# A change to a kernel

A Trainium2 kernel in raw Bass. Each change is traced through the code before it is run; then its result is given, and at the end why.

## The inputs

The reference program's inputs, by name, type and shape:

~~~text
r_bottom_mlp_out: float32 [2048, 128]
ids: int32 [2048, 27]
tbl_0: float32 [1000, 128]
tbl_1: float32 [12500, 128]
tbl_2: float32 [1000, 128]
tbl_3: float32 [1000, 128]
tbl_4: float32 [125000, 128]
tbl_5: float32 [1000, 128]
tbl_6: float32 [1250, 128]
tbl_7: float32 [1250, 128]
tbl_8: float32 [1000, 128]
tbl_9: float32 [1250, 128]
tbl_10: float32 [1000, 128]
tbl_11: float32 [12500, 128]
tbl_12: float32 [1000, 128]
tbl_13: float32 [12500, 128]
tbl_14: float32 [1000, 128]
tbl_15: float32 [1250, 128]
tbl_16: float32 [1250, 128]
tbl_17: float32 [1000, 128]
tbl_18: float32 [1000, 128]
tbl_19: float32 [12500, 128]
tbl_20: float32 [1250, 128]
tbl_21: float32 [1250, 128]
tbl_22: float32 [1250, 128]
tbl_23: float32 [12500, 128]
tbl_24: float32 [1000, 128]
tbl_25: float32 [1250, 128]
tbl_26: float32 [1000, 128]
W_top1: float32 [607, 512]
b_top1: float32 [512]
W_top2: float32 [512, 256]
b_top2: float32 [256]
W_top3: float32 [256, 1]
~~~

## The kernel

This version passes the check below. Parts that the changes do not touch are left out, as marked.

~~~python
import concourse.bass as bass
from concourse import mybir
from contextlib import ExitStack
BATCH, FEATURES, D = 2048, 27, 128
SMALL_VOCAB = 1000
ONEHOT_TABLES = 12
BLOCK, HALF, TILE = 512, 256, 128
BLOCKS, HALVES, TILES = BATCH // BLOCK, BATCH // HALF, BLOCK // TILE
FIRST, LAST, END = 0, BLOCKS - 1, HALVES - 1
PAD = 32
GROUP = 4
J = HALF // GROUP
PG = FEATURES - 1
PAIRS = FEATURES * PG // 2
CHUNK_AT = (0, 120, 231, 351)
CHUNKS = tuple(b - a for a, b in zip(CHUNK_AT, CHUNK_AT[1:]))
CHUNK = max(CHUNKS)
H1, H2 = 512, 256
HIGH, LOW = 0, 1
def is_at(i, h):
    return isinstance(i, int) and i == h
def slots(vocabs):
    onehot = [f for f in range(FEATURES) if vocabs[f] == SMALL_VOCAB][:ONEHOT_TABLES]
    gathered = [f for f in range(FEATURES) if f not in onehot]
    return gathered, onehot
def pair_rows(order):
    rows = []
    for f in range(1, FEATURES):
        for g in range(f):
            a, b = max(order[f], order[g]), min(order[f], order[g])
            rows.append(D + a * (a - 1) // 2 + b)
    return rows
def pair_reads():
    reads = []
    for n in range(PG):
        at = n * (n + 1) // 2
        c = [at < edge for edge in CHUNK_AT[1:]].index(True)
        cuts = (0, 16, n + 1) if n + 1 in (17, 19, 23) else (0, n + 1)
        for a, b in zip(cuts, cuts[1:]):
            reads.append((n, c, at - CHUNK_AT[c] + a, a, b))
    return reads
def dlrm_tower(nc, bottom, ids, ids_onehot, tables, w_bottom_a, w_pairs, w_bottom_b, b1, w2, b2, w3, scratch, out):
    fp32, fp32r, i32 = mybir.dt.float32, mybir.dt.float32r, mybir.dt.int32
    ALU = mybir.AluOpType
    ACT = mybir.ActivationFunctionType
    gathered, onehot = slots([t.shape[0] for t in tables])
    NG, NO = len(gathered), len(onehot)
    VB = 8
    VP = SMALL_VOCAB // VB
    VP_A = VP // 16 * 16
    FQ = 4
    TQ = (NG + FQ - 1) // FQ
    ID_SLOTS = 3
    HOT_SLOTS = 4
    PIECES = 4
    PIECE = BLOCK // PIECES
    PER_SLOT = NO // ID_SLOTS
    assert TQ == 4 and VP <= 128 and NO == 12
    HOTS = NO * VB
    HOTS_INSIDE = HOTS - NO
# ... lines 61 to 68 left out
    BUILDS = len(plan)
    BUILD_BANKS, GRAM_BANKS = 2, 4
    banks = [use[1] % BUILD_BANKS if use[0] == "hot" else
             BUILD_BANKS + use[2] % GRAM_BANKS if use[1] < 3 else (use[2] + NO) % BUILD_BANKS for use in plan]
    def bank_slots(u):
        return range(u * FQ, min((u + 1) * FQ, NG))
    def nth(*use):
        return plan.index(use)
    def used_count(i, a):
        return HOTS_INSIDE * i + a - a // VB + 1
    JT = TILE // GROUP
    DUO = GROUP // 2
    STRIP = DUO * PAD
    GB = JT // 4
    TILE_GRAMS = 2
    GRAMS = TILE_GRAMS * TILES
    GM = STRIP + DUO * FEATURES - 1
    EB = JT // 2
    GR = (GROUP - 1) * PAD + PG
    RB = 4
    RG = (PG + RB - 1) // RB
    M1, M2 = H1 // 128, H2 // 128
    reads = pair_reads()
    READS = len(reads)
    CHUNK_READS = [len([r for r in reads if r[1] == c]) for c in range(3)]
    DENSE = M1 + M2 + 1
    TAIL = RG + 3
    ctx = ExitStack()
    with ctx:
        def sb(name, shape, dt):
            return ctx.enter_context(nc.sbuf_tensor(name, shape, dt))
        def sem(name):
            return ctx.enter_context(nc.semaphore(name))
        def here():
            return (nc.sbuf_base + 31) // 32 * 32
        def over(name, shape, dt, at):
            return nc.alloc_sbuf_tensor_at(name, shape, dt, offset=at)
        WORD = 4
        embT_at = here()
# ... lines 108 to 110 left out
        raw = [over(f"raw{q}", [128, VB * D], fp32, table_at + (2 * q + LOW) * VB * D * WORD) for q in range(NO)]
        hot_at = here()
        hot = sb("hot", [128, HOT_SLOTS, BLOCK], fp32r)
        botT_at = here()
        botT = sb("botT", [128, 2, HALF], fp32r)
        bot = over("bot", [128, HALF], fp32, botT_at + LOW * HALF * WORD)
        pairT_at = here()
        pairT = sb("pairT", [CHUNK, 2, 3, HALF], fp32r)
        pairX = over("pairX", [CHUNK, 3, HALF], fp32, pairT_at + LOW * 3 * HALF * WORD)
        h2 = over("h2", [128, M2, HALF], fp32, pairT_at)
        h1_at = here()
        h1 = sb("h1", [128, M1, HALF], fp32)
        y = over("y", [1, HALF], fp32, h1_at)
        gram_at = here()
        gram = sb("gram", [GM, DUO, PG, JT], fp32)
        gram_end = over("gram_end", [GR, PG, J], fp32, gram_at)
        w1b_more = over("w1b_more", [128, H1], fp32, gram_at)
        w1p_at = here()
        w1p = sb("w1p", [CHUNK, 2, 3, H1], fp32r)
        w1p_raw = over("w1p_raw", [CHUNK, 3, H1], fp32, w1p_at + LOW * 3 * H1 * WORD)
        w1b_at = here()
        w1b = sb("w1b", [128, 2, H1], fp32r)
        w1b_raw = over("w1b_raw", [128, H1], fp32, w1b_at + LOW * H1 * WORD)
        w2s = sb("w2s", [128, M1, H2], fp32)
        w3s = sb("w3s", [128, M2], fp32)
        b1s = sb("b1s", [128, M1], fp32)
# ... lines 137 to 140 left out
        vocab_i = sb("vocab_i", [128, 1], i32)
        vocab = sb("vocab", [128, 1], fp32)
        ident = sb("ident", [128, 128], fp32)
        end_botT = over("end_botT", [128, 2, HALF], fp32r, hot_at)
        end_bot = over("end_bot", [128, HALF], fp32, hot_at + LOW * HALF * WORD)
        KIB = 1024
        packed = over("packed", [J, GROUP, PAIRS], fp32, embT_at)
        end_pairT = over("end_pairT", [CHUNK, 2, 3, HALF], fp32r, embT_at + 6 * KIB)
        end_h1 = over("end_h1", [128, M1, HALF], fp32, embT_at + 12 * KIB)
        end_h2 = over("end_h2", [128, M2, HALF], fp32, embT_at + 16 * KIB)
        end_y = over("end_y", [1, HALF], fp32, embT_at + 18 * KIB)
        ps_build = [ctx.enter_context(nc.psum_tensor(f"ps_build{i}", [128, 512], fp32)) for i in range(BUILD_BANKS)]
        ps_gram = [ctx.enter_context(nc.psum_tensor(f"ps_gram{i}", [128, 1024], fp32)) for i in range(2)]
        ps_dense = [ctx.enter_context(nc.psum_tensor(f"ps_dense{i}", [128, 512], fp32)) for i in range(2)]
        consts_made = sem("consts_made")
        weights_in = sem("weights_in")
# ... lines 157 to 160 left out
        bot_in = sem("bot_in")
        gram_out = sem("gram_out")
        pairs_in = [sem(f"pairs_in{c}") for c in range(3)]
        table_high = sem("table_high")
        table_low = sem("table_low")
        w1b_added = sem("w1b_added")
        weights_high = sem("weights_high")
        weights_low = sem("weights_low")
        loads_begun = sem("loads_begun")
        gathers_begun = sem("gathers_begun")
        gather_sent = sem("gather_sent")
# ... lines 172 to 176 left out
        gram_dve = sem("gram_dve")
        gram_act = sem("gram_act")
        densed = sem("densed")
        bot_high = sem("bot_high")
        bot_low = sem("bot_low")
        pair_high = sem("pair_high")
        pair_low = sem("pair_low")
        h1_made = sem("h1_made")
        dense_act = sem("dense_act")
        end_bot_in = sem("end_bot_in")
        end_bot_high = sem("end_bot_high")
        end_bot_low = sem("end_bot_low")
        end_densed = sem("end_densed")
        end_pair_high = sem("end_pair_high")
        end_pair_low = sem("end_pair_low")
        end_h1_made = sem("end_h1_made")
        end_act = sem("end_act")
        pack_dve = sem("pack_dve")
# ... lines 195 to 198 left out
        WEIGHT_LOADS = 7
        TILE_OUT = 16 * GROUP
        def gram_piece(b):
            src = gram_banks[b][0:GM, 0:GB * DUO * PG].rearrange("p (g c) -> p c g", g=GB)
            return gram.rearrange("p k n j -> p (k n) j")[:, :, b * GB:(b + 1) * GB], src
        def end_piece(t, b):
            src = gram_banks[2 * t + b][0:GR, 0:EB * PG].rearrange("p (g n) -> p n g", n=PG)
            return gram_end[:, :, t * JT + b * EB:t * JT + (b + 1) * EB], src
        gram_banks = [b[:, h * 512:(h + 1) * 512] for b in ps_gram for h in (0, 1)]
        end_ring = gram_banks + ps_build
        def build_at(s):
            return (ps_build + gram_banks)[banks[s]]
        def dense_at(w):
            return ps_dense[w % 2]
        def end_at(w):
            return end_ring[w % len(end_ring)]
        def pack_pieces(u):
            for n in range(u * RB, min((u + 1) * RB, PG)):
                f = n + 1
                at = f * (f - 1) // 2
                src = end_at(u)[0:J, (n % RB) * 128:(n % RB + 1) * 128]
                yield packed[0:J, :, at:at + f], src.rearrange("p (k g) -> p k g", k=GROUP)[:, :, 0:f]
        block = ctx.enter_context(nc.Block())
        @block.sync
        def _(sp):
            def load_idx(s, t0, t1):
                src = ids.rearrange("(t p) f -> p t f", p=TILE)
                sp.dma_start(idx[:, t0:t1, :], src[:, t0:t1, :]).then_inc(idx_in[s], 16)
            def load_ids(n):
                src = ids_onehot[n:n + 1, 0:BLOCK]
                sp.dma_start(id_raw[:, n % ID_SLOTS, :], src.broadcast_to([128, BLOCK])).then_inc(id_in[n % ID_SLOTS], 16)
            def load_id_piece(i, n, p):
                if p == 0:
                    ids_free(i, n)
                src = ids_onehot[n:n + 1, i * BLOCK + p * PIECE:i * BLOCK + (p + 1) * PIECE]
                dst = id_raw[:, n % ID_SLOTS, p * PIECE:(p + 1) * PIECE]
                sp.dma_start(dst, src.broadcast_to([128, PIECE])).then_inc(id_in[n % ID_SLOTS], 16)
            def pace(i, g):
                if g < (TILES - 1) * NG or i < LAST:
                    sp.wait_ge(gather_sent, NG * (TILES * i + 1) + g + 1)
            def load_table(q):
                src = tables[onehot[q]].rearrange("(p v) d -> p (v d)", v=VB)
                sp.dma_start(raw[q][0:VP_A, :], src[0:VP_A, :]).then_inc(raw_in[q], 16)
                sp.dma_start(raw[q][VP_A:VP, :], src[VP_A:VP, :]).then_inc(raw_in[q], 16)
            def ids_free(i, n):
                h, m = (i, n - ID_SLOTS) if n >= ID_SLOTS else (i - 1, [m for m in range(NO) if m % ID_SLOTS == n][-1])
                sp.wait_ge(hot_made, HOTS * h + VB * (m + 1))
                sp.sem_inc(loads_begun, 1)
            def dense_free(h):
                if not is_at(h, 0):
                    sp.wait_ge(densed, DENSE * (h - 1) + M1)
            def load_bottom(h, at):
                dense_free(h)
                sp.sem_inc(loads_begun, 1)
                sp.dma_start(bot[:, :], bottom[:, bass.ds(at, HALF)]).then_inc(bot_in, 16)
            def write_gram(i, t):
                sp.wait_ge(gram_dve, GRAMS * i + TILE_GRAMS * (t + 1))
                sp.wait_ge(gram_act, GRAMS * i + TILE_GRAMS * (t + 1))
                sp.sem_inc(loads_begun, 1)
                for k in range(GROUP):
                    row = k // DUO * STRIP + k % DUO * FEATURES
                    src = gram[row:row + PG, k % DUO, :, :].rearrange("p n j -> p (n j)")
                    sp.dma_start(scratch[t * GROUP + k, :, :, :].rearrange("r n j -> r (n j)"), src).then_inc(gram_out, 16)
            def pairs_written(i, half):
                sp.wait_ge(gram_out, TILE_OUT * (TILES * i + 2 * half + 2))
                sp.sem_inc(loads_begun, 1)
            def read_pairs(half, s):
                src = scratch[half * 2 * GROUP:(half + 1) * 2 * GROUP, :, :, :].rearrange("g r n j -> r g n j")
                n, c, p, a, b = reads[s]
                sp.dma_start(pairX[p:p + b - a, c, :].rearrange("p (g j) -> p g j", j=JT),
                             src[a:b, :, n, :]).then_inc(pairs_in[c], 16)
            def store(h, at, src=y):
                sp.wait_ge(dense_act, (M2 + 1) * (h + 1))
                sp.sem_inc(loads_begun, 1)
                sp.dma_start(out[bass.ds(at, HALF), :].rearrange("b o -> o b"), src[:, :]).then_inc(out_done, 16)
            def one_block(i, at, more=True):
                a, b = 2 * i - 2, 2 * i - 1
                later = [(n, p) for n in range(ID_SLOTS, NO) for p in range(PIECES)]
                load_bottom(a, at - BLOCK)
                pairs_written(i - 1, 0)
                for s in range(READS):
                    pace(i, 7 * s // 8)
                    read_pairs(0, s)
                    load_id_piece(i, *later[s])
                for n, p in later[READS:]:
                    load_id_piece(i, n, p)
                load_bottom(b, at - HALF)
                pairs_written(i - 1, 1)
                for s in range(READS):
                    pace(i, 34 + 4 * s // 7)
                    read_pairs(1, s)
                store(a, at - BLOCK)
                for t in range(TILES if more else 2):
                    write_gram(i, t)
                    if more and t < ID_SLOTS:
                        for p in range(PIECES):
                            load_id_piece(i + 1, t, p)
# ... lines 296 to 331 left out
        def _(pool):
            nc.gpsimd.iota(vocab_i[:, :], pattern=[[1, 1]], base=0, channel_multiplier=VB).then_inc(consts_made, 1)
            nc.gpsimd.memset(ident[:, :], 0.0).then_inc(consts_made, 1)
            pool.wait_ge(consts_made, 2)
            nc.gpsimd.affine_select(out=ident[:, :], in_=ident[:, :], compare_op=ALU.not_equal, fill=1.0, base=0,
                                    pattern=[[-1, 128]], channel_multiplier=1).then_inc(consts_made, 1)
            def gather(i, t):
                for u in range(TQ):
                    h, before = (i, t - 2) if t >= 2 else (i - 1, t + 2)
                    if h >= 0:
                        pool.wait_ge(built, BUILDS * h + nth("rows", before, u) + 1)
                    pool.sem_inc(gathers_begun, 1)
                    for s in bank_slots(u):
                        f = gathered[s]
                        nc.gpsimd.indirect_dma_start(
                            rows[:, t % 2, s * D:(s + 1) * D], None, tables[f],
                            bass.IndirectOffsetOnAxis(idx[:, TILES * i + t, f:f + 1], 0)).then_inc(rows_in[t % 2][u], 16)
                        pool.sem_inc(gather_sent, 1)
            pool.wait_ge(idx_in[0], 16)
            gather(0, 0)
            pool.wait_ge(idx_in[1], 16)
            for t in range(1, TILES):
                gather(0, t)
            for i in range(1, BLOCKS):
                for t in range(TILES):
                    gather(i, t)
        @block.vector
        def _(dve):
            def low_part(dst, whole, high):
                return nc.vector.tensor_tensor(dst, whole, high.bitcast(fp32), ALU.subtract)
            def split_table(q):
                dve.wait_ge(table_high, q + 1)
                low_part(table[0:VP, q, LOW, :], raw[q][0:VP, :], table[0:VP, q, HIGH, :]).then_inc(table_low, 1)
            def make_hot(i, a):
                n, v = a // VB, a % VB
                s = n % ID_SLOTS
                shifted = id_raw[0:VP, s, :].bitcast(fp32)
                if v == 0:
                    use = n // ID_SLOTS + 1
                    dve.wait_ge(id_in[s], 16 * (use if i == FIRST else PER_SLOT + PIECES * (PER_SLOT * (i - 1) + use)))
                    nc.vector.tensor_scalar(shifted, id_raw[0:VP, s, :], vocab[0:VP, 0:1], None,
                                            ALU.subtract).then_inc(id_shifted, 1)
                    dve.wait_ge(id_shifted, NO * i + n + 1)
                if a >= HOT_SLOTS or not is_at(i, FIRST):
                    h, used = (i, a - HOT_SLOTS) if a >= HOT_SLOTS else (i - 1, a - HOT_SLOTS + HOTS)
                    if used % VB == VB - 1:
                        dve.wait_ge(built, BUILDS * h + nth("hot", used // VB) + 1)
                    else:
                        dve.wait_ge(hot_used, used_count(h, used))
                nc.vector.tensor_scalar(hot[0:VP, a % HOT_SLOTS, :], shifted, float(v), None,
                                        ALU.is_equal).then_inc(hot_made, 1)
            def empty_gram(i, t):
                if not (is_at(i, FIRST) and t == 0):
                    dve.wait_ge(gram_out, TILE_OUT * (TILES * i + t))
                for n in range(2):
                    dve.wait_ge(grammed[0], GRAMS * i + TILE_GRAMS * t + n + 1)
                    nc.vector.tensor_copy(*gram_piece(2 * n + 0)).then_inc(gram_dve, 1)
            def empty_end(t):
                if t == 0:
                    dve.wait_ge(gram_out, TILE_OUT * (TILES * LAST + 2))
                dve.wait_ge(grammed[0], GRAMS * LAST + 2 * TILE_GRAMS + t + 1)
                nc.vector.tensor_copy(*end_piece(t, 0)).then_inc(gram_dve, 1)
            def bottom_low(h):
                dve.wait_ge(bot_high, h + 1)
                low_part(botT[:, LOW, :], bot[:, :], botT[:, HIGH, :]).then_inc(bot_low, 1)
            def pairs_low(h):
                for c in range(3):
                    n = CHUNKS[c]
                    dve.wait_ge(pair_high, 3 * h + c + 1)
                    low_part(pairT[0:n, LOW, c, :], pairX[0:n, c, :], pairT[0:n, HIGH, c, :]).then_inc(pair_low, 1)
            def split_weights():
                dve.wait_ge(weights_in, 16 * WEIGHT_LOADS)
                nc.vector.tensor_tensor(w1b_raw[:, :], w1b_raw[:, :], w1b_more[:, :], ALU.add).then_inc(w1b_added, 1)
                dve.wait_ge(weights_high, 1)
                low_part(w1p[:, LOW, :, :], w1p_raw[:, :, :], w1p[:, HIGH, :, :]).then_inc(weights_low, 1)
                dve.wait_ge(weights_high, 2)
                low_part(w1b[:, LOW, :], w1b_raw[:, :], w1b[:, HIGH, :]).then_inc(weights_low, 1)
            def grams(i):
                empty_gram(i, 0)
                if i > FIRST:
                    bottom_low(2 * i - 1)
                    pairs_low(2 * i - 1)
                empty_gram(i, 1)
                make_hot(i + 1, 0)
                make_hot(i + 1, 1)
                empty_gram(i, 2)
                make_hot(i + 1, 2)
                make_hot(i + 1, 3)
                empty_gram(i, 3)
            def hots(i):
                for a in range(HOT_SLOTS, HOTS):
                    make_hot(i, a)
                    if a == VB * 9 - 1:
                        bottom_low(2 * i - 2)
                        pairs_low(2 * i - 2)
            dve.wait_ge(consts_made, 1)
            nc.vector.tensor_copy(vocab[:, :], vocab_i[:, :]).then_inc(dve_step, 1)
            dve.wait_ge(dve_step, 1)
            split_table(0)
            for n in range(NO):
                for v in range(VB):
                    make_hot(FIRST, n * VB + v)
                    if v == 3 and n + 1 < NO:
                        split_table(n + 1)
            split_weights()
            grams(FIRST)
            for i in range(1, LAST):
                hots(i)
                grams(i)
            hots(LAST)
            empty_gram(LAST, 0)
            bottom_low(2 * LAST - 1)
            pairs_low(2 * LAST - 1)
            empty_gram(LAST, 1)
            empty_end(0)
            dve.wait_ge(end_bot_high, 1)
            low_part(end_botT[:, LOW, :], end_bot[:, :], end_botT[:, HIGH, :]).then_inc(end_bot_low, 1)
            empty_end(1)
            for u in range(0, RG, 2):
                dve.wait_ge(end_densed, u + 1)
                for dst, src in pack_pieces(u):
                    last = nc.vector.tensor_copy(dst, src)
                last.then_inc(pack_dve, 1)
            for c in range(3):
                n = CHUNKS[c]
                dve.wait_ge(end_pair_high, c + 1)
                low_part(end_pairT[0:n, LOW, c, :], end_at(RG + c)[0:n, 0:HALF],
                         end_pairT[0:n, HIGH, c, :]).then_inc(end_pair_low, 1)
            bottom_low(END - 1)
            pairs_low(END - 1)
        @block.scalar
        def _(act):
            def load_weights():
                for dst, src in ((w1b_raw[:, :], w_bottom_a), (w1b_more[:, :], w_bottom_b),
                                 (w1p_raw[:, :, :], w_pairs.rearrange("(c p) h -> p c h", c=3)),
                                 (w2s[:, :, :], w2.rearrange("(c p) h -> p c h", p=128)),
                                 (w3s[:, :], w3), (b1s[:, :], b1), (b2s[:, :], b2)):
                    act.dma_start(dst, src).then_inc(weights_in, 16)
            def split_table(q):
                act.wait_ge(raw_in[q], 32)
                nc.scalar.copy(table[0:VP, q, HIGH, :], raw[q][0:VP, :]).then_inc(table_high, 1)
            def split_weights():
                act.wait_ge(weights_in, 16 * WEIGHT_LOADS)
                nc.scalar.copy(w1p[:, HIGH, :, :], w1p_raw[:, :, :]).then_inc(weights_high, 1)
                act.wait_ge(w1b_added, 1)
                nc.scalar.copy(w1b[:, HIGH, :], w1b_raw[:, :]).then_inc(weights_high, 1)
            def emb_hot(i, n):
                s = nth("hot", n)
                act.wait_ge(built, BUILDS * i + s + 1)
                nc.scalar.copy(embT[:, :, NG + n], build_at(s)[:, :]).then_inc(emb_done, 1)
            def emb_rows(i, t, u):
                s = nth("rows", t, u)
                n = len(bank_slots(u))
                act.wait_ge(built, BUILDS * i + s + 1)
                src = build_at(s)[:, 0:n * 128].rearrange("p (f b) -> p b f", f=n)
                nc.scalar.copy(embT[:, t * TILE:(t + 1) * TILE, u * FQ:u * FQ + n], src).then_inc(emb_done, 1)
            def empty_gram(i, t):
                if not (is_at(i, FIRST) and t == 0):
                    act.wait_ge(gram_out, TILE_OUT * (TILES * i + t))
                for n in range(2):
                    act.wait_ge(grammed[1], GRAMS * i + TILE_GRAMS * t + n + 1)
                    nc.scalar.copy(*gram_piece(2 * n + 1)).then_inc(gram_act, 1)
            def empty_end(t):
                if t == 0:
                    act.wait_ge(gram_out, TILE_OUT * (TILES * LAST + 2))
                act.wait_ge(grammed[1], GRAMS * LAST + 2 * TILE_GRAMS + t + 1)
                nc.scalar.copy(*end_piece(t, 1)).then_inc(gram_act, 1)
            def bottom_high(h):
                act.wait_ge(bot_in, 16 * (h + 1))
                nc.scalar.copy(botT[:, HIGH, :], bot[:, :]).then_inc(bot_high, 1)
            def pairs_high(h):
                for c in range(3):
                    n = CHUNKS[c]
                    act.wait_ge(pairs_in[c], 16 * CHUNK_READS[c] * (h + 1))
                    nc.scalar.copy(pairT[0:n, HIGH, c, :], pairX[0:n, c, :]).then_inc(pair_high, 1)
            def layer1(h, m):
                if m == 0 and not is_at(h, 0):
                    act.wait_ge(out_done, 16 * h)
                act.wait_ge(densed, DENSE * h + m + 1)
                nc.scalar.activation(h1[:, m, :], dense_at(m)[:, 0:HALF], ACT.Relu,
                                     bias=b1s[:, m:m + 1]).then_inc(h1_made, 1)
            def layer2(h, m):
                act.wait_ge(densed, DENSE * h + M1 + m + 1)
                nc.scalar.activation(h2[:, m, :], dense_at(M1 + m)[:, 0:HALF], ACT.Relu,
                                     bias=b2s[:, m:m + 1]).then_inc(dense_act, 1)
            def layer3(h):
                act.wait_ge(densed, DENSE * h + DENSE)
                bank = dense_at(M1 + M2)[0:1, 0:HALF]
                nc.scalar.copy(y[:, :].rearrange("p (t j k) -> p t k j", t=2, k=GROUP),
                               bank.rearrange("p (t k j) -> p t k j", t=2, k=GROUP)).then_inc(dense_act, 1)
            def one_block(i, dense):
                for use in order:
                    if use[0] == "hot":
                        emb_hot(i, use[1])
                        if is_at(i, FIRST):
                            if use[1] + 2 < NO:
                                split_table(use[1] + 2)
                            if use[1] == NO - 4:
                                load_weights()
                            if use[1] == NO - 1:
                                split_weights()
                    elif use[0] == "rows":
                        emb_rows(i, use[1], use[2])
                        if dense and use[1:] in ((1, 1), (3, 2)):
                            h = 2 * i - 2 + use[1] // 2
                            bottom_high(h)
                            pairs_high(h)
                    elif use[0] == "gram":
                        if is_at(i, LAST) and use[1] >= 2:
                            empty_end(use[1] - 2)
                        else:
                            empty_gram(i, use[1])
                    elif dense:
                        h = 2 * i - 2 + use[1]
                        if use[0] == "one":
                            layer1(h, 2 * use[2])
                            layer1(h, 2 * use[2] + 1)
                        elif use[0] == "two":
                            for m in range(M2):
                                layer2(h, m)
                        else:
                            layer3(h)
                    if is_at(i, LAST) and use == ("one", 1, 1):
                        act.wait_ge(end_bot_in, 16)
                        nc.scalar.copy(end_botT[:, HIGH, :], end_bot[:, :]).then_inc(end_bot_high, 1)
            split_table(0)
            split_table(1)
            one_block(FIRST, False)
# ... lines 560 to 562 left out
            for u in range(1, RG, 2):
                act.wait_ge(end_densed, u + 1)
                for dst, src in pack_pieces(u):
                    last = nc.scalar.copy(dst, src)
                last.then_inc(pack_act, 1)
            for c in range(3):
                n = CHUNKS[c]
                act.wait_ge(end_densed, RG + c + 1)
                nc.scalar.copy(end_pairT[0:n, HIGH, c, :], end_at(RG + c)[0:n, 0:HALF]).then_inc(end_pair_high, 1)
            bottom_high(END - 1)
            pairs_high(END - 1)
            for m in range(M1):
                act.wait_ge(end_densed, TAIL + m + 1)
                nc.scalar.activation(end_h1[:, m, :], end_at(TAIL + m)[:, 0:HALF], ACT.Relu,
                                     bias=b1s[:, m:m + 1]).then_inc(end_h1_made, 1)
            for m in range(M1):
                layer1(END - 1, m)
            for m in range(M2):
                act.wait_ge(end_densed, TAIL + M1 + m + 1)
                nc.scalar.activation(end_h2[:, m, :], end_at(TAIL + M1 + m)[:, 0:HALF], ACT.Relu,
                                     bias=b2s[:, m:m + 1]).then_inc(end_act, 1)
# ... lines 584 to 590 left out
        def _(pe):
            def build_bank(i, s):
                same = [n for n in range(BUILDS) if banks[n] == banks[s]]
                if s > same[0]:
                    pe.wait_ge(emb_done, BUILDS * i + same[same.index(s) - 1] + 1)
                elif not is_at(i, FIRST):
                    pe.wait_ge(emb_done, BUILDS * (i - 1) + same[-1] + 1)
                    if banks[s] >= BUILD_BANKS:
                        pe.wait_ge(gram_dve, GRAMS * i)
                        pe.wait_ge(gram_act, GRAMS * i)
                return build_at(s)
            def dense_bank(h, w):
                if w < 2:
                    if not is_at(h, 0):
                        pe.wait_ge(dense_act, (M2 + 1) * h - w)
                elif w < 2 + M1:
                    pe.wait_ge(h1_made, M1 * h + w - 1)
                else:
                    pe.wait_ge(dense_act, (M2 + 1) * h + 1)
                return dense_at(w)
            def end_bank(w):
                freed = w - len(end_ring)
                if 0 <= freed < RG:
                    pe.wait_ge(pack_act if freed % 2 else pack_dve, freed // 2 + 1)
                elif RG <= freed < TAIL:
                    pe.wait_ge(end_pair_low, freed - RG + 1)
                elif freed >= TAIL:
                    pe.wait_ge(end_h1_made, freed - TAIL + 1)
                return end_at(w)
            def onehot_unit(i, n):
                bank = build_bank(i, nth("hot", n))
                if is_at(i, FIRST):
                    pe.wait_ge(table_low, n + 1)
                for v in range(VB):
                    a = n * VB + v
                    pe.wait_ge(hot_made, HOTS * i + a + 1)
                    for bits in (HIGH, LOW):
                        last = nc.tensor.matmul(bank[:, :], table[0:VP, n, bits, v * D:(v + 1) * D],
                                                hot[0:VP, a % HOT_SLOTS, :],
                                                start=(v == bits == 0), stop=(v == VB - 1 and bits == LOW))
                    last.then_inc(built if v == VB - 1 else hot_used, 1)
            def transpose_rows(i, t, u):
                bank = build_bank(i, nth("rows", t, u))
                pe.wait_ge(rows_in[t % 2][u], 16 * len(bank_slots(u)) * (2 * i + t // 2 + 1))
                for f, s in enumerate(bank_slots(u)):
                    last = nc.tensor.transpose(bank[:, f * 128:(f + 1) * 128], rows[:, t % 2, s * D:(s + 1) * D], ident[:, :])
                last.then_inc(built, 1)
            def built_before(i, t):
                pe.wait_ge(emb_done, BUILDS * i + (BUILDS if t == 3 else BUILDS - TQ))
# ... lines 640 to 653 left out
            def end_products(t):
                built_before(LAST, t + 2)
                if t == 0:
                    pe.wait_ge(gram_dve, GRAMS * LAST + 2 * TILE_GRAMS)
                    pe.wait_ge(gram_act, GRAMS * LAST + 2 * TILE_GRAMS)
                for b in range(2):
                    for g in range(EB):
                        for k in range(GROUP):
                            x = embT[:, (t + 2) * TILE + (b * EB + g) * GROUP + k, :]
                            last = nc.tensor.matmul(gram_banks[2 * t + b][PAD * k:PAD * k + PG, g * PG:(g + 1) * PG],
                                                    x[:, 0:PG], x[:, 1:FEATURES], start=True, stop=True,
                                                    tile_position=(0, PAD * k))
                    last.then_inc(grammed[b], 1)
            def split_product(bank, w, x, first=False, end=False):
                for m, (a, b) in enumerate(((HIGH, HIGH), (HIGH, LOW), (LOW, HIGH))):
                    last = nc.tensor.matmul(bank, w(a), x(b), start=(first and m == 0), stop=(end and m == 2))
                return last
            def bottom_step(bank, x, m):
                split_product(bank, lambda a: w1b[:, a, m * 128:(m + 1) * 128], lambda b: x[:, b, :], first=True)
            def pairs_step(bank, x, m, c):
                n = CHUNKS[c]
                return split_product(bank, lambda a: w1p[0:n, a, c, m * 128:(m + 1) * 128], lambda b: x[0:n, b, c, :],
                                     end=(c == 2))
            def layer1(h, m):
                bank = dense_bank(h, m)[:, 0:HALF]
                if m == 0:
                    pe.wait_ge(bot_low, h + 1)
                if m == 0 and is_at(h, 0):
                    pe.wait_ge(weights_low, 2)
                bottom_step(bank, botT, m)
                for c in range(3):
                    if m == 0:
                        pe.wait_ge(pair_low, 3 * h + c + 1)
                    last = pairs_step(bank, pairT, m, c)
                last.then_inc(densed, 1)
            def layer2(h, m):
                bank = dense_bank(h, M1 + m)
                for c in range(M1):
                    if m == 0:
                        pe.wait_ge(h1_made, M1 * h + c + 1)
                    last = nc.tensor.matmul(bank[:, 0:HALF], w2s[:, c, m * 128:(m + 1) * 128], h1[:, c, :],
                                            start=(c == 0), stop=(c == M1 - 1))
                last.then_inc(densed, 1)
            def layer3(h):
                bank = dense_bank(h, M1 + M2)
                for c in range(M2):
                    pe.wait_ge(dense_act, (M2 + 1) * h + c + 1)
                    last = nc.tensor.matmul(bank[0:1, 0:HALF], w3s[:, c:c + 1], h2[:, c, :],
                                            start=(c == 0), stop=(c == M2 - 1))
                last.then_inc(densed, 1)
            def relayout():
                pe.wait_ge(gram_dve, GRAMS * LAST + 2 * TILE_GRAMS + 2)
                pe.wait_ge(gram_act, GRAMS * LAST + 2 * TILE_GRAMS + 2)
                for u in range(RG):
                    bank = end_bank(u)
                    for n in range(u * RB, min((u + 1) * RB, PG)):
                        last = nc.tensor.transpose(bank[0:J, (n % RB) * 128:(n % RB) * 128 + GR], gram_end[0:GR, n, :],
                                                   ident[0:GR, 0:GR])
                    last.then_inc(end_densed, 1)
            def pairs_back():
                pe.wait_ge(pack_dve, (RG + 1) // 2)
                pe.wait_ge(pack_act, RG // 2)
                for c in range(3):
                    bank = end_bank(RG + c)
                    for k in range(GROUP):
                        last = nc.tensor.transpose(bank[0:CHUNKS[c], k * J:(k + 1) * J],
                                                   packed[0:J, k, CHUNK_AT[c]:CHUNK_AT[c + 1]], ident[0:J, 0:J])
                    last.then_inc(end_densed, 1)
            def end_layer1():
                pe.wait_ge(end_bot_low, 1)
                for m in range(M1):
                    bottom_step(end_bank(TAIL + m)[:, 0:HALF], end_botT, m)
                for m in range(M1):
                    for c in range(3):
                        if m == 0:
                            pe.wait_ge(end_pair_low, c + 1)
                        last = pairs_step(end_at(TAIL + m)[:, 0:HALF], end_pairT, m, c)
                    last.then_inc(end_densed, 1)
            def end_layer2():
                for m in range(M2):
                    bank = end_bank(TAIL + M1 + m)
                    for c in range(M1):
                        if m == 0:
                            pe.wait_ge(end_h1_made, c + 1)
                        last = nc.tensor.matmul(bank[:, 0:HALF], w2s[:, c, m * 128:(m + 1) * 128], end_h1[:, c, :],
                                                start=(c == 0), stop=(c == M1 - 1))
                    last.then_inc(end_densed, 1)
            def end_layer3():
                bank = end_bank(TAIL + M1 + M2)
                for c in range(M2):
                    pe.wait_ge(end_act, c + 1)
                    last = nc.tensor.matmul(bank[0:1, 0:HALF], w3s[:, c:c + 1], end_h2[:, c, :],
                                            start=(c == 0), stop=(c == M2 - 1))
                last.then_inc(end_densed, 1)
            def one_block(i, dense):
                for use in order:
                    if use[0] == "hot":
                        onehot_unit(i, use[1])
                    elif use[0] == "rows":
                        transpose_rows(i, use[1], use[2])
                    elif use[0] == "gram":
                        if is_at(i, LAST) and use[1] >= 2:
                            end_products(use[1] - 2)
                        else:
                            pair_products(i, use[1])
                    elif dense:
                        h = 2 * i - 2 + use[1]
                        if use[0] == "one":
                            layer1(h, 2 * use[2])
                            layer1(h, 2 * use[2] + 1)
                        elif use[0] == "two":
                            for m in range(M2):
                                layer2(h, m)
                        else:
                            layer3(h)
# ... lines 769 to 787 left out
def kernel(**inputs):
# ... lines 789 to 800 left out
    w_pairs = _np.zeros((3, CHUNK, H1), w1.dtype)
# ... lines 802 to 816 left out
    def operand(name, a):
        a = _np.ascontiguousarray(a)
        arrays[name + "_dram"] = a
        return nc.dram_tensor(name + "_dram", a.shape, _mybir.dt.from_np(a.dtype), kind="ExternalInput").ap()
# ... lines 821 to 823 left out
    args["scratch"] = nc.dram_tensor("gram_dram", (TILES * GROUP, PG, PG, TILE // GROUP), _mybir.dt.float32, kind="Internal").ap()
    args["out"] = nc.dram_tensor("y_dram", (BATCH, 1), _mybir.dt.float32, kind="ExternalOutput").ap()
# ... lines 826 to 829 left out
~~~

## The check

Each version is built for the chip and then run in the instruction-level simulator with its race detector on. The run must end, and the outputs must be finite and agree with the reference within bounds. A version can fail by a data race, a semaphore race, a deadlock, NaN or inf, wrong values, a read of memory that it has not written, or a refusal by the build. The simulator fills memory that was never written with NaN and refuses most reads of bytes that still belong to an earlier tile.

## Change 1, to the kernel above

~~~diff
--- before.py
+++ after.py
@@ -111,13 +111,9 @@
         raw = [over(f"raw{q}", [128, VB * D], fp32, table_at + (2 * q + LOW) * VB * D * WORD) for q in range(NO)]
         hot_at = here()
         hot = sb("hot", [128, HOT_SLOTS, BLOCK], fp32r)
-        botT_at = here()
-        botT = sb("botT", [128, 2, HALF], fp32r)
-        bot = over("bot", [128, HALF], fp32, botT_at + LOW * HALF * WORD)
-        pairT_at = here()
-        pairT = sb("pairT", [CHUNK, 2, 3, HALF], fp32r)
-        pairX = over("pairX", [CHUNK, 3, HALF], fp32, pairT_at + LOW * 3 * HALF * WORD)
-        h2 = over("h2", [128, M2, HALF], fp32, pairT_at)
+        bot = sb("bot", [128, HALF], fp32)
+        pairT = sb("pairT", [CHUNK, 3, HALF], fp32)
+        h2 = sb("h2", [128, M2, HALF], fp32)
         h1_at = here()
         h1 = sb("h1", [128, M1, HALF], fp32)
         y = over("y", [1, HALF], fp32, h1_at)
@@ -125,12 +121,8 @@
         gram = sb("gram", [GM, DUO, PG, JT], fp32)
         gram_end = over("gram_end", [GR, PG, J], fp32, gram_at)
         w1b_more = over("w1b_more", [128, H1], fp32, gram_at)
-        w1p_at = here()
-        w1p = sb("w1p", [CHUNK, 2, 3, H1], fp32r)
-        w1p_raw = over("w1p_raw", [CHUNK, 3, H1], fp32, w1p_at + LOW * 3 * H1 * WORD)
-        w1b_at = here()
-        w1b = sb("w1b", [128, 2, H1], fp32r)
-        w1b_raw = over("w1b_raw", [128, H1], fp32, w1b_at + LOW * H1 * WORD)
+        w1p = sb("w1p", [CHUNK, 3, H1], fp32)
+        w1b = sb("w1b", [128, H1], fp32)
         w2s = sb("w2s", [128, M1, H2], fp32)
         w3s = sb("w3s", [128, M2], fp32)
         b1s = sb("b1s", [128, M1], fp32)
@@ -141,11 +133,10 @@
         vocab_i = sb("vocab_i", [128, 1], i32)
         vocab = sb("vocab", [128, 1], fp32)
         ident = sb("ident", [128, 128], fp32)
-        end_botT = over("end_botT", [128, 2, HALF], fp32r, hot_at)
-        end_bot = over("end_bot", [128, HALF], fp32, hot_at + LOW * HALF * WORD)
+        end_bot = over("end_bot", [128, HALF], fp32, hot_at)
         KIB = 1024
         packed = over("packed", [J, GROUP, PAIRS], fp32, embT_at)
-        end_pairT = over("end_pairT", [CHUNK, 2, 3, HALF], fp32r, embT_at + 6 * KIB)
+        end_pairT = over("end_pairT", [CHUNK, 3, HALF], fp32, embT_at + 6 * KIB)
         end_h1 = over("end_h1", [128, M1, HALF], fp32, embT_at + 12 * KIB)
         end_h2 = over("end_h2", [128, M2, HALF], fp32, embT_at + 16 * KIB)
         end_y = over("end_y", [1, HALF], fp32, embT_at + 18 * KIB)
@@ -164,8 +155,6 @@
         table_high = sem("table_high")
         table_low = sem("table_low")
         w1b_added = sem("w1b_added")
-        weights_high = sem("weights_high")
-        weights_low = sem("weights_low")
         loads_begun = sem("loads_begun")
         gathers_begun = sem("gathers_begun")
         gather_sent = sem("gather_sent")
@@ -177,18 +166,12 @@
         gram_dve = sem("gram_dve")
         gram_act = sem("gram_act")
         densed = sem("densed")
-        bot_high = sem("bot_high")
-        bot_low = sem("bot_low")
-        pair_high = sem("pair_high")
-        pair_low = sem("pair_low")
         h1_made = sem("h1_made")
         dense_act = sem("dense_act")
         end_bot_in = sem("end_bot_in")
-        end_bot_high = sem("end_bot_high")
-        end_bot_low = sem("end_bot_low")
         end_densed = sem("end_densed")
-        end_pair_high = sem("end_pair_high")
-        end_pair_low = sem("end_pair_low")
+        end_pair_act = sem("end_pair_act")
+        end_pair_dve = sem("end_pair_dve")
         end_h1_made = sem("end_h1_made")
         end_act = sem("end_act")
         pack_dve = sem("pack_dve")
@@ -265,7 +248,7 @@
             def read_pairs(half, s):
                 src = scratch[half * 2 * GROUP:(half + 1) * 2 * GROUP, :, :, :].rearrange("g r n j -> r g n j")
                 n, c, p, a, b = reads[s]
-                sp.dma_start(pairX[p:p + b - a, c, :].rearrange("p (g j) -> p g j", j=JT),
+                sp.dma_start(pairT[p:p + b - a, c, :].rearrange("p (g j) -> p g j", j=JT),
                              src[a:b, :, n, :]).then_inc(pairs_in[c], 16)
             def store(h, at, src=y):
                 sp.wait_ge(dense_act, (M2 + 1) * (h + 1))
@@ -391,26 +374,11 @@
                     dve.wait_ge(gram_out, TILE_OUT * (TILES * LAST + 2))
                 dve.wait_ge(grammed[0], GRAMS * LAST + 2 * TILE_GRAMS + t + 1)
                 nc.vector.tensor_copy(*end_piece(t, 0)).then_inc(gram_dve, 1)
-            def bottom_low(h):
-                dve.wait_ge(bot_high, h + 1)
-                low_part(botT[:, LOW, :], bot[:, :], botT[:, HIGH, :]).then_inc(bot_low, 1)
-            def pairs_low(h):
-                for c in range(3):
-                    n = CHUNKS[c]
-                    dve.wait_ge(pair_high, 3 * h + c + 1)
-                    low_part(pairT[0:n, LOW, c, :], pairX[0:n, c, :], pairT[0:n, HIGH, c, :]).then_inc(pair_low, 1)
-            def split_weights():
+            def add_weights():
                 dve.wait_ge(weights_in, 16 * WEIGHT_LOADS)
-                nc.vector.tensor_tensor(w1b_raw[:, :], w1b_raw[:, :], w1b_more[:, :], ALU.add).then_inc(w1b_added, 1)
-                dve.wait_ge(weights_high, 1)
-                low_part(w1p[:, LOW, :, :], w1p_raw[:, :, :], w1p[:, HIGH, :, :]).then_inc(weights_low, 1)
-                dve.wait_ge(weights_high, 2)
-                low_part(w1b[:, LOW, :], w1b_raw[:, :], w1b[:, HIGH, :]).then_inc(weights_low, 1)
+                nc.vector.tensor_tensor(w1b[:, :], w1b[:, :], w1b_more[:, :], ALU.add).then_inc(w1b_added, 1)
             def grams(i):
                 empty_gram(i, 0)
-                if i > FIRST:
-                    bottom_low(2 * i - 1)
-                    pairs_low(2 * i - 1)
                 empty_gram(i, 1)
                 make_hot(i + 1, 0)
                 make_hot(i + 1, 1)
@@ -421,9 +389,6 @@
             def hots(i):
                 for a in range(HOT_SLOTS, HOTS):
                     make_hot(i, a)
-                    if a == VB * 9 - 1:
-                        bottom_low(2 * i - 2)
-                        pairs_low(2 * i - 2)
             dve.wait_ge(consts_made, 1)
             nc.vector.tensor_copy(vocab[:, :], vocab_i[:, :]).then_inc(dve_step, 1)
             dve.wait_ge(dve_step, 1)
@@ -433,48 +398,35 @@
                     make_hot(FIRST, n * VB + v)
                     if v == 3 and n + 1 < NO:
                         split_table(n + 1)
-            split_weights()
+            add_weights()
             grams(FIRST)
             for i in range(1, LAST):
                 hots(i)
                 grams(i)
             hots(LAST)
             empty_gram(LAST, 0)
-            bottom_low(2 * LAST - 1)
-            pairs_low(2 * LAST - 1)
             empty_gram(LAST, 1)
             empty_end(0)
-            dve.wait_ge(end_bot_high, 1)
-            low_part(end_botT[:, LOW, :], end_bot[:, :], end_botT[:, HIGH, :]).then_inc(end_bot_low, 1)
             empty_end(1)
             for u in range(0, RG, 2):
                 dve.wait_ge(end_densed, u + 1)
                 for dst, src in pack_pieces(u):
                     last = nc.vector.tensor_copy(dst, src)
                 last.then_inc(pack_dve, 1)
-            for c in range(3):
-                n = CHUNKS[c]
-                dve.wait_ge(end_pair_high, c + 1)
-                low_part(end_pairT[0:n, LOW, c, :], end_at(RG + c)[0:n, 0:HALF],
-                         end_pairT[0:n, HIGH, c, :]).then_inc(end_pair_low, 1)
-            bottom_low(END - 1)
-            pairs_low(END - 1)
+            n = CHUNKS[1]
+            dve.wait_ge(end_densed, RG + 2)
+            nc.vector.tensor_copy(end_pairT[0:n, 1, :], end_at(RG + 1)[0:n, 0:HALF]).then_inc(end_pair_dve, 1)
         @block.scalar
         def _(act):
             def load_weights():
-                for dst, src in ((w1b_raw[:, :], w_bottom_a), (w1b_more[:, :], w_bottom_b),
-                                 (w1p_raw[:, :, :], w_pairs.rearrange("(c p) h -> p c h", c=3)),
+                for dst, src in ((w1b[:, :], w_bottom_a), (w1b_more[:, :], w_bottom_b),
+                                 (w1p[:, :, :], w_pairs.rearrange("(c p) h -> p c h", c=3)),
                                  (w2s[:, :, :], w2.rearrange("(c p) h -> p c h", p=128)),
                                  (w3s[:, :], w3), (b1s[:, :], b1), (b2s[:, :], b2)):
                     act.dma_start(dst, src).then_inc(weights_in, 16)
             def split_table(q):
                 act.wait_ge(raw_in[q], 32)
                 nc.scalar.copy(table[0:VP, q, HIGH, :], raw[q][0:VP, :]).then_inc(table_high, 1)
-            def split_weights():
-                act.wait_ge(weights_in, 16 * WEIGHT_LOADS)
-                nc.scalar.copy(w1p[:, HIGH, :, :], w1p_raw[:, :, :]).then_inc(weights_high, 1)
-                act.wait_ge(w1b_added, 1)
-                nc.scalar.copy(w1b[:, HIGH, :], w1b_raw[:, :]).then_inc(weights_high, 1)
             def emb_hot(i, n):
                 s = nth("hot", n)
                 act.wait_ge(built, BUILDS * i + s + 1)
@@ -496,14 +448,6 @@
                     act.wait_ge(gram_out, TILE_OUT * (TILES * LAST + 2))
                 act.wait_ge(grammed[1], GRAMS * LAST + 2 * TILE_GRAMS + t + 1)
                 nc.scalar.copy(*end_piece(t, 1)).then_inc(gram_act, 1)
-            def bottom_high(h):
-                act.wait_ge(bot_in, 16 * (h + 1))
-                nc.scalar.copy(botT[:, HIGH, :], bot[:, :]).then_inc(bot_high, 1)
-            def pairs_high(h):
-                for c in range(3):
-                    n = CHUNKS[c]
-                    act.wait_ge(pairs_in[c], 16 * CHUNK_READS[c] * (h + 1))
-                    nc.scalar.copy(pairT[0:n, HIGH, c, :], pairX[0:n, c, :]).then_inc(pair_high, 1)
             def layer1(h, m):
                 if m == 0 and not is_at(h, 0):
                     act.wait_ge(out_done, 16 * h)
@@ -528,14 +472,8 @@
                                 split_table(use[1] + 2)
                             if use[1] == NO - 4:
                                 load_weights()
-                            if use[1] == NO - 1:
-                                split_weights()
                     elif use[0] == "rows":
                         emb_rows(i, use[1], use[2])
-                        if dense and use[1:] in ((1, 1), (3, 2)):
-                            h = 2 * i - 2 + use[1] // 2
-                            bottom_high(h)
-                            pairs_high(h)
                     elif use[0] == "gram":
                         if is_at(i, LAST) and use[1] >= 2:
                             empty_end(use[1] - 2)
@@ -551,9 +489,6 @@
                                 layer2(h, m)
                         else:
                             layer3(h)
-                    if is_at(i, LAST) and use == ("one", 1, 1):
-                        act.wait_ge(end_bot_in, 16)
-                        nc.scalar.copy(end_botT[:, HIGH, :], end_bot[:, :]).then_inc(end_bot_high, 1)
             split_table(0)
             split_table(1)
             one_block(FIRST, False)
@@ -565,12 +500,10 @@
                 for dst, src in pack_pieces(u):
                     last = nc.scalar.copy(dst, src)
                 last.then_inc(pack_act, 1)
-            for c in range(3):
+            for c in (0, 2):
                 n = CHUNKS[c]
                 act.wait_ge(end_densed, RG + c + 1)
-                nc.scalar.copy(end_pairT[0:n, HIGH, c, :], end_at(RG + c)[0:n, 0:HALF]).then_inc(end_pair_high, 1)
-            bottom_high(END - 1)
-            pairs_high(END - 1)
+                nc.scalar.copy(end_pairT[0:n, c, :], end_at(RG + c)[0:n, 0:HALF]).then_inc(end_pair_act, 1)
             for m in range(M1):
                 act.wait_ge(end_densed, TAIL + m + 1)
                 nc.scalar.activation(end_h1[:, m, :], end_at(TAIL + m)[:, 0:HALF], ACT.Relu,
@@ -608,12 +541,14 @@
                 else:
                     pe.wait_ge(dense_act, (M2 + 1) * h + 1)
                 return dense_at(w)
+            def end_pairs_out(c):
+                pe.wait_ge(end_pair_dve if c == 1 else end_pair_act, c // 2 + 1)
             def end_bank(w):
                 freed = w - len(end_ring)
                 if 0 <= freed < RG:
                     pe.wait_ge(pack_act if freed % 2 else pack_dve, freed // 2 + 1)
                 elif RG <= freed < TAIL:
-                    pe.wait_ge(end_pair_low, freed - RG + 1)
+                    end_pairs_out(freed - RG)
                 elif freed >= TAIL:
                     pe.wait_ge(end_h1_made, freed - TAIL + 1)
                 return end_at(w)
@@ -664,26 +599,22 @@
                                                     x[:, 0:PG], x[:, 1:FEATURES], start=True, stop=True,
                                                     tile_position=(0, PAD * k))
                     last.then_inc(grammed[b], 1)
-            def split_product(bank, w, x, first=False, end=False):
-                for m, (a, b) in enumerate(((HIGH, HIGH), (HIGH, LOW), (LOW, HIGH))):
-                    last = nc.tensor.matmul(bank, w(a), x(b), start=(first and m == 0), stop=(end and m == 2))
-                return last
             def bottom_step(bank, x, m):
-                split_product(bank, lambda a: w1b[:, a, m * 128:(m + 1) * 128], lambda b: x[:, b, :], first=True)
+                nc.tensor.matmul(bank, w1b[:, m * 128:(m + 1) * 128], x[:, :], start=True, stop=False)
             def pairs_step(bank, x, m, c):
                 n = CHUNKS[c]
-                return split_product(bank, lambda a: w1p[0:n, a, c, m * 128:(m + 1) * 128], lambda b: x[0:n, b, c, :],
-                                     end=(c == 2))
+                return nc.tensor.matmul(bank, w1p[0:n, c, m * 128:(m + 1) * 128], x[0:n, c, :],
+                                        start=False, stop=(c == 2))
             def layer1(h, m):
                 bank = dense_bank(h, m)[:, 0:HALF]
                 if m == 0:
-                    pe.wait_ge(bot_low, h + 1)
+                    pe.wait_ge(bot_in, 16 * (h + 1))
                 if m == 0 and is_at(h, 0):
-                    pe.wait_ge(weights_low, 2)
-                bottom_step(bank, botT, m)
+                    pe.wait_ge(w1b_added, 1)
+                bottom_step(bank, bot, m)
                 for c in range(3):
                     if m == 0:
-                        pe.wait_ge(pair_low, 3 * h + c + 1)
+                        pe.wait_ge(pairs_in[c], 16 * CHUNK_READS[c] * (h + 1))
                     last = pairs_step(bank, pairT, m, c)
                 last.then_inc(densed, 1)
             def layer2(h, m):
@@ -720,13 +651,13 @@
                                                    packed[0:J, k, CHUNK_AT[c]:CHUNK_AT[c + 1]], ident[0:J, 0:J])
                     last.then_inc(end_densed, 1)
             def end_layer1():
-                pe.wait_ge(end_bot_low, 1)
+                pe.wait_ge(end_bot_in, 16)
                 for m in range(M1):
-                    bottom_step(end_bank(TAIL + m)[:, 0:HALF], end_botT, m)
+                    bottom_step(end_bank(TAIL + m)[:, 0:HALF], end_bot, m)
                 for m in range(M1):
                     for c in range(3):
                         if m == 0:
-                            pe.wait_ge(end_pair_low, c + 1)
+                            end_pairs_out(c)
                         last = pairs_step(end_at(TAIL + m)[:, 0:HALF], end_pairT, m, c)
                     last.then_inc(end_densed, 1)
             def end_layer2():
~~~

### Trace

1. The diff, hunk by hunk.
 - Buffers: `botT`, `pairX`, `w1p_raw`, `w1b_raw`, `end_botT` go. `bot`, `pairT`, `w1p`, `w1b` become single fp32 buffers, `h2` gets its own bytes, `end_bot` moves to `hot_at`, and `end_pairT` halves.
 - Semaphores: the high/low pairs for weights, bottom, pairs and end go; `end_pair_act` and `end_pair_dve` are new.
 - SP: `read_pairs` writes `pairT`.
 - DVE: `bottom_low`, `pairs_low` and the low parts of the weights go; `add_weights` keeps the add; chunk 1 of the end pairs is copied here.
 - ACT: `split_weights`, `bottom_high`, `pairs_high` and the `end_botT` copy go; end chunks 0 and 2 are copied here.
 - PE: one fp32 matmul replaces three fp32r ones; waits move to `bot_in`, `pairs_in[c]`, `w1b_added`, `end_bot_in` and `end_pairs_out`.

2. Space. Per partition: bottom 2048 to 1024 bytes, pairs 6144 to 3072 plus 2048 for `h2`, `w1p` 12288 to 6144, `w1b` 4096 to 2048. The sum falls by 10240 bytes.

3. Is `bot` overwritten while PE reads it? M1=4, M2=2, so DENSE=7. `load_bottom(h)` waits `densed >= 7*(h-1)+4`. For h=1 that is 4, reached after `layer1(0, 3)`, the last reader of half 0. For h=5 it is 32, which is four past 28. PE reads only after `pe.wait_ge(bot_in, 16 * (h + 1))`, and load h+1 cannot start before then, so the count is exact. Closed by `dense_free`.

4. Is `pairT` safe the same way? In `one_block`, SP passes `load_bottom(a, ...)` before the first `read_pairs(0, s)` and `load_bottom(b, ...)` before `read_pairs(1, s)`. PE waits `16 * CHUNK_READS[c] * (h + 1)`, the full count of each chunk, and no read of the next half can add to it early. Rows read are `x[0:n, c, :]` with n = 120, 111, 120, exactly the rows the reads fill. The final reads for half 6 lie in SP lines left out.

5. Could `h2` be overwritten early in its new place? ACT writes `h2` for h after `densed >= 7h+5`. PE's `layer3(h-1)` is earlier in PE program order, and ACT's own `layer3(h-1)` waited for 7h. Reads wait on `dense_act`. No gap there.

6. Matmul operands. `w1b`, `bot`, `w1p` and `pairT` are all fp32, in SBUF from partition 0, with N=256 and at most 128 rows; the output goes to half a bank. `bottom_step` has start=True, and only c=2 stops. Layers 2 and 3 already use fp32 operands in this form.

7. End section. `end_pairs_out(c)`: c=0 waits act 1, c=1 waits dve 1, c=2 waits act 2. ACT copies c=0 then c=2, so its counts are 1 and 2. `end_ring` has 6 banks, RG=7 and TAIL=10: uses 7, 8, 9 sit in banks 1, 2, 3, so DVE (bank 2) and ACT (banks 1 and 3) never share one. `end_pairT` starts at 6144 bytes and `packed` takes 4*351*4 = 5616, so they stay apart. `end_bot` covers bytes 0 to 1023 of hot slot 0; the old pair covered 0 to 2047 of that slot, but SP's guard for its load is left out.

8. Removed waits, by engine. DVE loses waits on `bot_high`, `pair_high`, `weights_high`, `end_bot_high` and `end_pair_high`; its removed reads go with them. ACT loses `bot_in`, `pairs_in` and `end_bot_in` along with the copies, plus two in `split_weights`: `act.wait_ge(weights_in, 16 * WEIGHT_LOADS)` and `act.wait_ge(w1b_added, 1)`. Did these order anything other than the removed copies?

9. ACT reads of `b1s` and `b2s`: ACT `layer1(0, 0)` waits `densed >= 1`, PE incremented that after `pe.wait_ge(w1b_added, 1)`, and DVE incremented that after all seven loads. PE's reads of `w1p`, `w2s`, `w3s` follow the same chain.

10. Bytes that share space with a weight load: `w1b_more = over("w1b_more", [128, H1], fp32, gram_at)`. It takes 2048 bytes per partition at the start of `gram`. `gram` is [GM, 2, 26, 32] fp32, 6656 bytes, with GM = 64+54-1 = 117. A DMA begun in `load_weights` writes `w1b_more`; DVE reads it in `add_weights`. ACT writes `gram` in `empty_gram(FIRST, 0)` through `gram_piece(1)` and `gram_piece(3)`. GB=8, so piece 1 writes words 8 to 15 of each 32-word row; rows 0 to 15 lie within the first 2048 bytes. On partitions 0 to 116 these are bytes of `w1b_more`.

11. What now orders ACT's write after DVE's read? At i=FIRST, t=0 the `gram_out` wait is skipped: `if not (is_at(i, FIRST) and t == 0)`. What remains is `act.wait_ge(grammed[1], ... n + 1)`, values 1 and 2. PE's products for tile 0 follow `built_before(0, 0)`, a wait on `emb_done`, which ACT increments.

12. Follow that chain back to DVE. `emb_hot(0, 11)` needs `built`, PE needs `hot_made` = 96, and DVE makes hot 95 as its last trip of the `for n in range(NO)` loop. `add_weights()` comes after that loop. So ACT's write is ordered after hot 95, not after the add. The rows builds depend on gathers and `emb_done`, with no DVE event after the add. The body of `pair_products` is left out, but for the first tile DVE's only increment between hot 95 and its `gram_dve` is `w1b_added`, and the printed waits on that are only in PE's `layer1`, which is skipped at FIRST (dense is False).

13. The old order: `split_weights` ran on ACT at `use[1] == NO - 1`, before any gram use, since `built_before` for t=0 already needs BUILDS-TQ builds including all hots. Its wait on `w1b_added` put ACT's gram write after DVE's read. That edge is gone.

14. Does ACT having issued the DMA help? `load_weights` is issued on ACT's queue at n=8, but the Trainium skill's DMA page says ordering comes from the completion semaphore. ACT no longer waits for `weights_in`. So the DMA's write to `w1b_more` is also unordered against ACT's gram write. DVE's own `gram_piece(0)` write follows the add on the same in-order engine. Later tiles are safe: tile 1 waits `gram_out`, whose writes waited `gram_dve`, after the add.

15. Weighing. Space, dense buffers, operand types and the end section close on printed lines, apart from the SP lines left out that steps 4 and 7 name. One fault stands: ACT's first gram evacuation overlaps `w1b_more` with neither the load nor DVE's add ordered before it. In time the load may well finish first, so values could come out right, but the check's race detector looks for such an unordered pair. No new wait cycle appears. The expected result is a reported data race in `gram`/`w1b_more` between ACT's copy and DVE's add or the weight DMA; an edge inside `pair_products` would be the only escape.

Verdict before the run: it fails with a data race (chance of passing: 8 in 100).

### Result

The version failed with a data race.

~~~text
RaceCondition: Single-core race (core 0)
WRITE(gram) without proper synchronization with prior op READ(w1b_more_63) which is DVE instruction #122, but this WRITE is only synchronized with DVE instructions through #121.
Prior Instruction I-2217 : DVE TensorTensor wait:S[weights_in]>=112 out=[dt.float32@w1b_set:[[512, 128], [1, 512]]] in=[dt.float32@w1b_set:[[512, 128], [1, 512]], dt.float32@w1b_more_63_set:[[512, 128], [1, 512]]] op=AluOpType.add  update:S[w1b_added]++1
Current Instruction I-2219 : DVE TensorCopy wait:S[grammed0]>=1 out=[dt.float32@gram_set:[[1664, 117], [32, 52], [1, 8]]] in=[dt.float32@ps_gram0_set:[[1024, 117], [1, 52], [52, 8]]]  update:S[gram_dve]++1
~~~

## Trying a fix

The message's READ is DVE instruction #122, the add in `add_weights`, whose wait on `weights_in` >= 112 is 16*7. Its WRITE is the first `gram_piece(0)` copy, ordered only through #121. Step 14 trusted one engine's issue order, but completion needs a wait or an explicit drain. Removing `dve.wait_ge(weights_high, 2)` took the edge away: ACT raised that count after `w1b_added`. Steps 11 to 13 found ACT's twin. Both first writes need `w1b_added` >= 1; the skipped branch of each `empty_gram` supplies it for just that tile. The same slip touches scratch: `pairs_low(2 * i - 1)` before `empty_gram(i, 1)` put the reads of the second half before `write_gram(i, 2)` through `gram_dve`. The left-out order may not restore that, so SP waits for `pairs_in` there.

~~~diff
--- before.py
+++ after.py
@@ -273,4 +273,7 @@
                 store(a, at - BLOCK)
                 for t in range(TILES if more else 2):
+                    if t == 2:
+                        for c in range(3):
+                            sp.wait_ge(pairs_in[c], 16 * CHUNK_READS[c] * 2 * i)
                     write_gram(i, t)
                     if more and t < ID_SLOTS:
@@ -367,4 +370,6 @@
                 if not (is_at(i, FIRST) and t == 0):
                     dve.wait_ge(gram_out, TILE_OUT * (TILES * i + t))
+                else:
+                    dve.wait_ge(w1b_added, 1)
                 for n in range(2):
                     dve.wait_ge(grammed[0], GRAMS * i + TILE_GRAMS * t + n + 1)
@@ -441,4 +446,6 @@
                 if not (is_at(i, FIRST) and t == 0):
                     act.wait_ge(gram_out, TILE_OUT * (TILES * i + t))
+                else:
+                    act.wait_ge(w1b_added, 1)
                 for n in range(2):
                     act.wait_ge(grammed[1], GRAMS * i + TILE_GRAMS * t + n + 1)
~~~

Both engines now start their first gram write after the completed add, which itself waited for all seven loads. The add needs nothing from ACT after the hot builds, so no cycle forms. SP waits for reads that it has already issued, and 2*i halves is their exact total, so that wait must end. No space changes. The remaining risk is another ordering lost in the left-out order or the end loads, such as SP's guard for `end_bot`. Chance of passing: 82 in 100.

The patched version passed the check.

The run confirms that the patched version, not run on a chip, passes. The DVE wait cures the reported fault; just before `grams(FIRST)` would serve as well. No run tested the ACT or SP hunk alone. The SP hunk rests on the left-out `order`. Every read of the second half takes bytes that `write_gram(i, 2)` writes again, so all those reads have to finish first, but the left-out lines may already put them first, and then the hunk only repeats that order.

## Why change 1 failed

The deciding rule comes from the message: program order between two DVE instructions does not count as synchronization, so a write over bytes that DVE's add read needs the add's own completion. Before the change DVE had that through ACT's second increment of `weights_high`.

Whether a chip would suffer from the reported pair is unsettled. The Trainium skill's VectorE page measures a same-engine read after write as unsafe, while the reported pair is a write after a read. ACT's open write crosses engines.

The trace in hindsight. Right bytes and removed protection, but wrong pair: the trace blamed ACT's copy, while the message names DVE's.

Steps 10 to 13 decided it: the overlap, knowledge ending at hot 95, and the lost `w1b_added` edge.

Step 14 is false: "DVE's own `gram_piece(0)` write follows the add on the same in-order engine" closed the very pair reported. Step 15's "One fault stands" is false with it, since the reported pair is a second one. Step 8 stops short at "its removed reads go with them"; the `weights_high` wait also ordered DVE's later `gram` write after its add.

Steps 11 to 13 lean partly on the left-out `pair_products` and `order`. The message confirms that `grammed[0]` brings no knowledge of the add. The patched version closes ACT's fault; no run reported it.

To carry over. When a removed split or copy takes its waits along, check which accesses that stay in the kernel those waits also ordered, here the add's read and the later `gram` writes over the same bytes. Include pairs on one engine, since this checker wants a wait or an explicit drain even between two DVE instructions that conflict on the same bytes.
